# A change to a kernel

A Trainium2 kernel in raw Bass. Each change is traced through the code before it is run; then its result is given, and at the end why.

## The inputs

From the reference program:

~~~python
kernel_name = 'mk_early_fusion_embed_d4_tok_img768_r4_b00562'
~~~

The reference program's inputs, by name, type and shape:

~~~text
x: float32 [16, 3, 84, 84]
x_txt: int32 [16, 77]
L0_tok_conv_w: float32 [192, 3, 16, 16]
L0_tok_conv_b: float32 [192]
L0_tok_pos_table: float32 [1024, 192]
L0_txt_token_embeddings: float32 [50257, 192]
L0_attn_position_embeds: float32 [511, 192]
L0_attn_Wq: float32 [4, 48, 192]
L0_attn_Wk: float32 [4, 48, 192]
L0_attn_bk: float32 [768]
L0_attn_Wv: float32 [4, 48, 48]
L0_attn_bv: float32 [192]
L0_attn_r_kernel: float32 [192, 12, 64]
L0_attn_r_w_bias: float32 [12, 64]
L0_attn_r_r_bias: float32 [12, 64]
L0_attn_Wo: float32 [192, 192]
L0_attn_bo: float32 [192]
L0_attn_gamma: float32 [192]
L0_attn_beta: float32 [192]
L0_ffn_slots: float32 [64, 192]
L0_ffn_scale: float32 [64]
L0_ffn_fc1_weight: float32 [64, 192, 768]
L0_ffn_fc1_bias: float32 [64, 768]
L0_ffn_fc2_weight: float32 [64, 768, 192]
L0_ffn_fc2_bias: float32 [64, 192]
L0_ffn_norm_weight: float32 [192]
L1_attn_ln1_g: float32 [192]
L1_attn_ln1_b: float32 [192]
L1_attn_in_proj_w: float32 [192, 768]
L1_attn_conv_w: float32 [384, 4]
L1_attn_conv_b: float32 [384]
L1_attn_out_proj_w: float32 [384, 192]
L1_attn_ln2_g: float32 [192]
L1_attn_ln2_b: float32 [192]
L1_attn_qkv_w: float32 [192, 576]
L1_attn_qkv_b: float32 [576]
L1_attn_attn_proj_w: float32 [192, 192]
L1_attn_attn_proj_b: float32 [192]
L1_attn_ln3_g: float32 [192]
L1_attn_ln3_b: float32 [192]
L1_attn_ffn1_w: float32 [192, 768]
L1_attn_ffn1_b: float32 [768]
L1_attn_ffn2_w: float32 [768, 192]
L1_attn_ffn2_b: float32 [192]
L1_ffn_router_w: float32 [8, 192]
L1_ffn_w1: float32 [8, 512, 192]
L1_ffn_w2: float32 [8, 192, 512]
L2_attn_w_q: float32 [192, 768]
L2_attn_w_k: float32 [192, 768]
L2_attn_w_v: float32 [192, 768]
L2_attn_w_o: float32 [768, 192]
L2_attn_b_o: float32 [192]
L2_ffn_in_weight: float32 [768, 192]
L2_ffn_in_bias: float32 [768]
L2_ffn_out_weight: float32 [768, 192]
L3_attn_W_qkv: float32 [192, 576]
L3_attn_b_qkv: float32 [576]
L3_ffn_router_w: float32 [8, 192]
L3_ffn_w1: float32 [8, 192, 768]
L3_ffn_b1: float32 [8, 768]
L3_ffn_w2: float32 [8, 768, 192]
L3_ffn_b2: float32 [8, 192]
~~~

## The kernel

This version passes the check below. Parts that the changes do not touch are left out, as marked.

~~~python
from contextlib import ExitStack, contextmanager
import numpy as np
import concourse.bass as bass
from concourse import mybir
F32 = mybir.dt.float32
I32 = mybir.dt.int32
ACT = mybir.ActivationFunctionType
ALU = mybir.AluOpType
AX = mybir.AxisListType
NB = 16
T = 102
NPATCH = 25
D = 192
KD = 96
GB = 4
# ... lines 16 to 21 left out
FF = 768
FT = FF // 128
NSLOT = 64
# ... lines 25 to 28 left out
KCONV = 4
RING = 4
QUADS = 16
NREL = 2 * T - 1
# ... lines 33 to 39 stand in the diff
XRING, WRING, YRING, HRING = 7, 5, 4, 2
POS_PAIRS = ((0, 1), (3, 4), (2, 6), (5, 9), (7, 8), (10, 11))
MARKS = tuple(range(8))
W0_LOADS = 16 * (12 + 3 + 7)
# ... lines 44 to 48 left out
class Count:
# ... lines 50 to 77 left out
    def loop(self, engine, times):
# ... lines 79 to 82 left out
        with engine.Fori(0, times) as i:
# ... lines 84 to 87 left out
def build(nc, t, out, scratch, flat, notes):
    rows_in = nc.dram_tensor("rows_in", (T * NB, 2 * TILE), F32, kind="Internal").ap()
    rows_out = nc.dram_tensor("rows_out", (2 * T * NB + TILES * TILE, D), F32, kind="Internal").ap()
    ctx = ExitStack()
    with ctx:
        def sb(name, shape, dt=F32):
            return ctx.enter_context(nc.sbuf_tensor(name, shape, dt))
        sem = {}
        def signal(*names):
            for name in names:
                sem[name] = ctx.enter_context(nc.semaphore(name))
        KZ = sb("KZ", [128, 2, 6, TG])
# ... lines 100 to 107 stand in the diff
        X1 = sb("X1", [T, GB, D])
        XT = sb("XT", [KD, 2, TG])
        QT = sb("QT", [128, 6, TG])
        PB = [sb(f"PB{j}", [T, 4, T]) for j in range(2)]
# ... lines 112 to 119 stand in the diff
        PB.append(ON[1][:, 0:4 * T].rearrange("p (h t) -> p h t", h=4))
        per_slot = lambda buf: buf[:].rearrange("p h t -> p (h t)")[:, 0:GB * NSLOT].rearrange(
            "p (b s) -> p b s", b=GB)
        LG4, CW, DW = per_slot(PT[0]), per_slot(PB[1]), per_slot(PT[1])
        DP = PB[0][0:NSLOT, :, :]
        Y2 = [ON[j][0:NSLOT, 0:D] for j in range(2)]
# ... lines 126 to 137 stand in the diff
                   for js in (range(XRING), range(XRING, XRING + 2)))
        YO = [flat_ht[:, HRING * FF + j * D:HRING * FF + (j + 1) * D] for j in range(YRING)]
        HG = [flat_ht[:, j * FF:(j + 1) * FF] for j in range(HRING)]
        ONEHOT = [buf[0:T, 0:NB * TILE].rearrange("p (b s) -> p b s", b=NB) for buf in (V, flat_ht)]
        WORTH = AREA[0:T, 0:PICKS * 2 * TILES].rearrange("p (j n) -> p j n", j=PICKS)
        REACHED = AREA[0:T, PICKS * 2 * TILES:PICKS * (3 * TILES + 1)].rearrange("p (j n) -> p j n", j=PICKS)
        HIGH = flat_kt[0:T, 0:PICKS * TILES].rearrange("p (j n) -> p j n", j=PICKS)
        XS = [V[:].rearrange("p (b d) -> p b d", b=NB), SLOTS[0:T, 0:NB * D].rearrange("p (b d) -> p b d", b=NB)]
        YB = [WM[0:T, c * NB * D:(c + 1) * NB * D].rearrange("p (b d) -> p b d", b=NB) for c in range(2)]
        def second_weights(n):
            return WM[:, 0:NE * n * D].rearrange("p (e w) -> p e w", e=NE)
        def first_weights(r, n):
            c = r * (FF + FF // 2)
            return SLOTS[:, c:c + n], SLOTS[:, c + n:c + n + n // 2]
        XND = [XN, ON[0][:, 0:GB * D].rearrange("p (b d) -> p b d", b=GB)]
        SL, SL2 = ON[0][0:NSLOT, D:2 * D], ON[1][0:NSLOT, D:2 * D]
        ident = sb("ident", [128, 128])
# ... lines 155 to 173 left out
        WT8 = AREA[0:NE, 2 * NB * T:3 * NB * T].rearrange("p (b t) -> p b t", b=NB)
# ... lines 175 to 187 left out
        def area():
            at = [0]
            def piece(parts, *shape):
                n = int(np.prod(shape))
                ap = AREA[0:parts, at[0]:at[0] + n]
                at[0] += n
                assert at[0] <= 13620
                if len(shape) == 2:
                    ap = ap.rearrange("p (a b) -> p a b", a=shape[0])
                elif len(shape) == 3:
                    ap = ap.rearrange("p (a b c) -> p a b c", a=shape[0], b=shape[1])
                return ap
# ... lines 200 to 208 left out
        POS = [a0(T, HEADS, T) for _ in range(2)]
        patchT = HT[:, :, 0:NB * NPATCH].rearrange("p k (b n) -> p k b n", b=NB)
# ... lines 211 to 228 left out
        wf1, bf1, wf2, bf2 = a1(KD, 2, FF), a1(128, FT), a1(128, FT, D), a1(T, D)
# ... lines 230 to 232 left out
        wq2, wk2, wv2 = a2(KD, 2, FF), a2(KD, 2, FF), a2(KD, 2, FF)
        wo2, bo2 = a2(128, 6, D), a2(T, D)
        wi2, bi2, wu2 = a2(KD, 2, FF), a2(128, FT), a2(128, FT, D)
        wqkv3, bqk3, bv3 = a2(KD, 2, 3 * D), a2(KD, 4), a2(T, D)
        decay = a2(T, T)
        rt3, bb1, bb2 = a2(KD, 2, NE), a2(128, NE, FT), a2(NE, D)
# ... lines 239 to 247 left out
        signal("patches_loaded", "ids_loaded", "words_loaded", "w0_loaded", "w1_loaded", "w2_loaded",
# ... lines 249 to 257 left out
               "probs_in", "probs_ready",
               "sums_ready",
               "exp_ready",
# ... lines 261 to 268 stand in the diff
               "attn0_done", "attn1_done",
               "router_ready", "out_ready", "out_stored")
        block = ctx.enter_context(nc.Block())
        def head(buf, h, per_tile, dk, cols):
            unit, j = h // HPU, h % HPU
            p = (unit % per_tile) * (128 // per_tile)
            return buf[p:p + dk, (unit // per_tile) * HPU + j, cols]
        def cols(bb):
            return slice(bb * T, (bb + 1) * T)
# ... lines 278 to 286 left out
        def by_head(dv):
            width = 32 if dv == 16 else dv
            return V[:, 0:GB * HEADS * width].rearrange("p (h d) -> p h d", d=width)
# ... lines 290 to 292 left out
        def _(sp):
            at = Count("sp", notes)
            def load(dst, src, name):
                sp.dma_start(dst, src).then_inc(sem[name], at.one(name, 16))
            sp.sem_inc(sem["pr_stored"], at.one("pr_stored", 32))
            at.one("pos_used")
            load(patchT, t["patchT"], "patches_loaded")
            load(convT, t["convT"], "patches_loaded")
            load(posE[:, 0, :], t["pos_rows"], "patches_loaded")
            load(posE[:, 1, :], t["conv_b"], "patches_loaded")
            sp.wait_ge(sem["w0_cleared"], 3)
            for g in range(4):
                rows = slice((g % 2) * 48, (g % 2) * 48 + 48)
                for w, name in ((wq0, "Wq"), (wk0, "Wk")):
                    tiles = w[rows, g // 2, :].rearrange("p (j two d) -> p j two d", j=HPU, two=2)
                    load(tiles[:, :, g % 2, :], t[name][g].rearrange("i (j d) -> i j d", j=HPU), "w0_loaded")
                load(wv0[rows, g // 2, (g % 2) * 48:(g % 2) * 48 + 48], t["Wv"][g], "w0_loaded")
            load(rker, t["r_kernel"].rearrange("(k p) n -> p k n", p=KD), "w0_loaded")
            load(posT, t["posT"].rearrange("(k p) n -> p k n", p=KD), "w0_loaded")
            load(wo0, t["Wo"], "w0_loaded")
            for dst, name in ((rw0, "r_w_bias"), (rr0, "r_r_bias"), (bk0, "bk"), (bv0, "bv"), (bo0, "bo"),
                              (gamma0, "gamma"), (beta0, "beta")):
# ... lines 315 to 332 stand in the diff
                    sp.wait_ge(sem["pr_ready"], at.take("pr_ready"))
                    for r0, r1 in ROW_PARTS:
                        sp.dma_start(here[r0:r1], PR[r0:r1].rearrange("p h n -> p (h n)")
                                     ).then_inc(sem["pr_stored"], at.one("pr_stored", 16))
                    sp.wait_ge(sem["pr_stored"], at.now("pr_stored"))
                    if bb < 2:
                        sp.wait_ge(sem["pos_used"], at.now("pos_used"))
                    else:
                        sp.wait_ge(sem["pos_used"], at.take("pos_used"))
                    row = HEADS * NREL
                    for r0, r1 in ROW_PARTS:
                        shifted = bass.AP(tensor=flat.tensor,
                                          offset=(g * GB + bb) * (T * row) + (T - 1) + r0 * (row - 1),
                                          ap=[[row - 1, r1 - r0], [NREL, HEADS], [1, T]])
                        sp.dma_start(POS[bb % 2][r0:r1], shifted).then_inc(sem[f"pos_loaded{bb % 2}"], 16)
                for _ in range(2):
                    at.one("pos_used")
            def load_area(pieces, name):
# ... lines 351 to 360 stand in the diff
                       (g1, "ln_g", 0), (b1, "ln_b", 0), (bv1, "v1_b", 0), (bp1, "proj1_b", 0),
                       (bf1, "ffn1_b", 0), (bf2, "ffn2_b", 0)), "w1_loaded")
# ... lines 363 to 370 stand in the diff
                for g in range(NG):
                    sp.wait_ge(sem["rows_ready"], at.take("rows_ready"))
                    for c0, c1, to in ((0, D, 0), (TILE, D, D)):
                        for p0, p1 in ROW_PARTS:
                            there = rows_in.rearrange("(t b) d -> t b d", b=NB)[p0:p1, g * GB:(g + 1) * GB, to:to + c1 - c0]
                            sp.dma_start(there, XS[layer][p0:p1, g * GB:(g + 1) * GB, c0:c1]
                                         ).then_inc(sem["rows_stored"], 16)
                sp.wait_ge(sem["rows_stored"], at.take("rows_stored", STORED))
            def load_experts(w1, n):
                sp.wait_ge(sem["experts_known"], at.take("experts_known"))
                for i in range(TILES):
                    r = i % WRING
                    if i >= WRING:
                        sp.wait_ge(sem[f"expert_used{r}"], at.take(f"expert_used{r}"))
                    e = sp.value_load(EXPERTS[0:1, i:i + 1], min_val=0, max_val=NE - 1)
                    rows = w1[bass.ds(e, 1)].rearrange("o p k f -> (o p k) f")
                    all_rows, half_rows = first_weights(r, n)
                    sp.dma_start(all_rows, rows[0:128, 0:n]).then_inc(sem[f"expert_in{r}"], 16)
                    for j in range(2):
                        sp.dma_start(half_rows[64 * j:64 * j + 64, :], rows[128:192, j * (n // 2):(j + 1) * (n // 2)]
# ... lines 391 to 394 left out
            def load_outputs():
                for r in range(YRING):
                    sp.wait_ge(sem[f"scattered{r}"], at.take(f"scattered{r}", 16 * len(range(r, TILES, YRING))))
                for c in range(2):
                    half = rows_out[c * T * NB:(c + 1) * T * NB].rearrange("(t b) d -> t b d", b=NB)
                    for p0, p1 in ROW_PARTS:
                        sp.dma_start(YB[c][p0:p1], half[p0:p1]).then_inc(sem["y_loaded"], 16)
            sp.wait_ge(sem["attn1_done"], 1)
# ... lines 403 to 409 left out
            sp.wait_ge(sem["moe_done"], 1)
            sp.dma_start(second_weights(FT), t["m3w2"].rearrange("e p f d -> p e (f d)")
                         ).then_inc(sem["second_loaded"], 16)
            store_rows(1)
            load_experts(t["m3w1"], FF)
            load_outputs()
            with at.loop(sp, NG) as g:
                sp.wait_ge(sem["out_ready"], at.take("out_ready"))
                for p0, p1 in ROW_PARTS:
                    sp.dma_start(out[p0:p1, bass.ds(g * GB, GB), :], H[p0:p1, bass.ds(g * GB, GB), :]
                                 ).then_inc(sem["out_stored"], at.one("out_stored", 16))
            sp.wait_ge(sem["out_stored"], 2 * 16 * NG)
        @block.gpsimd
        def _(pool):
# ... lines 424 to 430 left out
            step(pool.memset(ident[:], 0.0))
            step(pool.affine_select(out=ident[:], in_=ident[:], compare_op=ALU.not_equal, fill=1.0, base=0,
# ... lines 433 to 439 left out
            for b in range(NB):
                pool.indirect_dma_start(H[NPATCH:, b, :], None, t["words"],
                                        bass.IndirectOffsetOnAxis(ap=IDS[:, b:b + 1], axis=0),
                                        bounds_check=VOCAB - 1, oob_is_err=False
                                        ).then_inc(sem["words_loaded"], 16)
            pool.memset(V[:], 0.0)
# ... lines 446 to 452 left out
            def power(half, rows=T, width=GB):
                pool.wait_ge(sem["power_in"], at.take("power_in"))
                pool.tensor_tensor(RS[0:rows, 0:width], VE[0:rows, 0:width], expo[0:rows, half, 0:width],
                                   ALU.pow).then_inc(sem["power_out"], at.one("power_out"))
            power(1, NSLOT, 1)
            def powers(n):
                for _ in range(n):
                    power(0)
            def probabilities():
                for n in range(UNITS):
                    pool.wait_ge(sem["sums_ready"], at.take("sums_ready"))
                    p = PB[n % 3][:, 0:HPU, :]
                    scale = RCU[:, n % 3, 0:HPU].unsqueeze(2).to_broadcast([T, HPU, T])
# ... lines 466 to 471 left out
            for half in range(2):
                pool.memset(KZ[64 - 64 * half:128 - 64 * half, half, :, :], 0.0
# ... lines 474 to 477 left out
                probabilities()
                powers(1)
            dispatch_powers()
# ... lines 481 to 493 stand in the diff
                           allow_small_or_imprecise_dtypes=True))
            step(pool.tensor_scalar(WITHIN, WITHIN, 1.0 / TILE, -1.0, ALU.mult, ALU.add))
            pool.affine_select(out=BEFORE, in_=ones[0:T, 0:T], compare_op=ALU.is_ge, fill=0.0, base=-1,
# ... lines 497 to 507 left out
            def gate(place):
                for c in range(CT3):
                    pool.wait_ge(sem["gate_ready"], at.take("gate_ready"))
                    pool.tensor_tensor(QT[:, CT3 * place + c, :], HT[:, c, :], HT[:, 3 + c, :], ALU.mult
# ... lines 512 to 531 left out
            def expert_rows(loads):
                pool.wait_ge(sem["places_ready"], at.take("places_ready"))
                pool.tensor_tensor(WORTH[:, :, TILES:2 * TILES], HIGH, GATES.unsqueeze(2).to_broadcast([T, PICKS, TILES]),
                                   ALU.mult).then_inc(sem["gates_ready"], 1)
                def gather(i):
                    pool.indirect_dma_start(XG[i % XRING], None, rows_in,
                                            bass.IndirectOffsetOnAxis(ap=TOKEN[:, i:i + 1], axis=0),
# ... lines 539 to 545 left out
                for i in range(TILES):
                    pool.wait_ge(sem["y_ready"], at.take("y_ready"))
                    pool.indirect_dma_start(rows_out, bass.IndirectOffsetOnAxis(ap=TARGET[:, i:i + 1], axis=0),
# ... lines 549 to 569 left out
        def _(dve):
# ... lines 571 to 578 left out
            def full(k):
                dve.wait_ge(sem[f"bank_full{k}"], at.take(f"bank_full{k}"))
                return psum[k]
# ... lines 582 to 584 left out
            def free(ins, k):
                ins.then_inc(sem[f"bank_free{k}"], at.one(f"bank_free{k}"))
                dve.wait_ge(sem[f"bank_free{k}"], at.now(f"bank_free{k}"))
# ... lines 588 to 1023 left out
        def _(act):
# ... lines 1025 to 1028 left out
            def full(k):
                act.wait_ge(sem[f"bank_full{k}"], at.take(f"bank_full{k}"))
                return psum[k]
            def free(ins, k):
                give(ins, f"bank_free{k}")
# ... lines 1034 to 1071 left out
            def attention(scale, pos=None):
                for s in range(STEPS):
# ... lines 1074 to 1081 left out
                    if 0 <= s - 2 < UNITS:
                        k = at.bank(TBANKS)
                        src = full(k)[0:T, 0:TU].rearrange("p (h t) -> p h t", h=HPU)
                        free(activation(PT[s % 2][:, 0:HPU, :], src, ACT.Copy), k)
# ... lines 1086 to 1093 left out
            free(activation(slT[:], src, ACT.Copy), k)
            act.wait_ge(sem["w0_loaded"], W0_LOADS)
            for p in range(6):
                k = at.bank(TBANKS)
                free(activation(RT[:, p, :], full(k)[:, 0:NREL], ACT.Copy), k)
            with at.loop(act, NG) as g:
# ... lines 1100 to 1105 left out
                def pos_rows():
                    act.wait_ge(sem["pr_stored"], at.now("pr_ready") * 32 + 32)
                    for h0, h1 in POS_PAIRS:
                        k = at.bank(XBANKS)
                        src = full(k)[0:T, 0:2 * NREL].rearrange("p (h n) -> p h n", h=2)
                        free(activation(PR[:, h0:h1 + 1:h1 - h0, 0:NREL], src, ACT.Copy), k)
# ... lines 1112 to 1120 left out
            with at.loop(act, NG // 2) as i:
                for g in (2 * i, 2 * i + 1):
# ... lines 1123 to 1125 left out
                    k = at.bank(TBANKS)
                    src = full(k)[0:NSLOT, 0:TG].rearrange("p (b t) -> p b t", b=GB)
                    free(activation(CT[:, bass.ds(g * GB, GB), :], src, ACT.Copy), k)
                    k = at.bank(TBANKS)
# ... lines 1130 to 1148 stand in the diff
            act.wait_ge(sem["w1_loaded"], 16 * W1_LOADS)
            act.wait_ge(sem["padded"], 1)
            with at.loop(act, NG) as g:
                turned(XT, g1[:, 0, :], b1[:, 0, :])
                for c in range(CT3):
                    act.wait_ge(sem["gated"], at.take("gated"))
                    k = at.bank(TBANKS)
                    free(activation(HT[:, 3 + c, :], full(k)[:, 0:TG], ACT.Silu), k)
                    act.wait_ge(sem["conv_ready"], at.take("conv_ready"))
                    give(activation(HT[:, c, :], HT[:, c, :], ACT.Silu), "gate_ready")
            with at.loop(act, NG) as g:
# ... lines 1160 to 1163 left out
                for j in range(3):
                    k = at.bank(XBANKS)
                    src = full(k)[:, 0:TG]
                    for u in range(UPB):
                        rows = slice(32 * u, 32 * u + 32)
                        last = activation(KALL[rows, 3 * u + j, :], src[rows], ACT.Identity,
                                          bias=bqk1[rows, 3 + j:4 + j])
                    free(last, k)
                attention(0.25)
            with at.loop(act, NG) as g:
                turned(XT, g1[:, 2, :], b1[:, 2, :])
                hidden(FT, ACT.Gelu, lambda m: bf1[:, m:m + 1])
# ... lines 1176 to 1183 left out
            with at.loop(act, NG) as g:
                turned(XT)
                for p in range(6):
                    k = at.bank(XBANKS)
                    free(activation(QT[:, p, :], full(k)[:, 0:TG], ACT.Copy), k)
                for p in range(6):
                    k = at.bank(XBANKS)
                    src = full(k)[:, 0:TG]
                    activation(KZ[0:64, 0, p, :], src[0:64], ACT.Copy)
                    free(activation(KZ[64:128, 1, p, :], src[64:128], ACT.Copy), k)
                attention(0.125)
            with at.loop(act, NG) as g:
                turned(XT)
                hidden(FT, ACT.Gelu, lambda m: bi2[:, m:m + 1])
# ... lines 1198 to 1211 left out
        def _(pe):
# ... lines 1213 to 1217 left out
            def filled(ins, k):
                ins.then_inc(sem[f"bank_full{k}"], at.one(f"bank_full{k}"))
                return k, at.now(f"bank_full{k}")
# ... lines 1221 to 1277 left out
            def attention(dk, per_tile, dv, wo, v_moved, pos=None, whole=False):
                pt_moved, o_moved = {}, {}
                for s in range(STEPS):
# ... lines 1281 to 1297 left out
                    if 0 <= n < UNITS:
# ... lines 1299 to 1304 left out
                        for j in range(HPU):
                            h = HPU * unit + j
                            row, rows, tile, _ = av_place(dv, h)
# ... lines 1308 to 1352 left out
            with at.loop(pe, NG) as g:
                xt()
                v_moved = []
                for first in range(0, GB, 2):
                    k, p = claim(OBANKS)
                    for bb in (first, first + 1):
                        for part in range(2):
                            c = (bb - first) * D + part * KD
                            last = pe.matmul(p[0:T, c:c + KD], XT[:, part, cols(bb)], wv0[:, part, :],
                                             start=True, stop=True)
                            say_taken(last)
                    v_moved.append(filled(last, k))
                def project(w):
                    out = []
                    for p6 in range(6):
                        k, p = claim(XBANKS)
                        part, c = p6 // 3, (p6 % 3) * 128
                        out.append(filled(pe.matmul(p[:, 0:TG], w[:, part, c:c + 128], XT[:, part, :],
                                                    start=True, stop=True), k))
                    return out
                def pos(bb):
                    for pair in POS_PAIRS:
                        k, p = claim(XBANKS)
                        for j, h in enumerate(pair):
                            last = pe.matmul(p[0:T, j * NREL:(j + 1) * NREL], head(QR, h, 2, 64, cols(bb)),
                                             head(RT, h, 2, 64, slice(0, NREL)), start=True, stop=True)
                        filled(last, k)
# ... lines 1380 to 1385 left out
            with at.loop(pe, NG // 2):
                for x in XND:
# ... lines 1388 to 1392 left out
                    filled(last, k)
# ... lines 1394 to 1397 left out
                    for bb in range(GB):
                        last = pe.transpose(psum[k][0:NSLOT, cols(bb)], LG4[:, bb, :], ident[0:T, 0:T])
# ... lines 1400 to 1403 left out
                    for bb in range(GB):
                        last = pe.transpose(p[0:NSLOT, cols(bb)], CW[:, bb, :], ident[0:T, 0:T])
                    filled(last, k)
                    pe.wait_ge(sem["slot_in"], at.take("slot_in"))
                    k, p = claim(TBANKS)
                    pe.sem_inc(sem["tensor_passed"], 1)
                    for bb in range(GB):
# ... lines 1411 to 1448 stand in the diff
                hidden_in[q] = []
                for part in range(2):
                    k, p = claim(SBANKS)
                    for f in range(3):
# ... lines 1453 to 1459 stand in the diff
            def turn_outputs(q):
                moved(slot_out[q])
                k, p = claim(OBANKS)
                for part in range(2):
# ... lines 1464 to 1473 stand in the diff
                if q > 0:
                    out_of_slots(q - 1)
                if q < QUADS:
# ... lines 1477 to 1481 left out
            for s in range(NB + 1):
                if s < NB:
                    k, p = claim(XBANKS)
                    for part in range(2):
                        last = pe.transpose(p[0:NSLOT, part * KD:(part + 1) * KD], Y2T[:, part, :, s],
                                            ident[0:KD, 0:KD])
                    y2[s] = filled(last, k)
                if s >= 1:
# ... lines 1490 to 1496 left out
                    if b % 2:
                        filled(last, kk)
# ... lines 1499 to 1502 left out
            def convolution_in():
                at.first_banks()
                xt()
                for c in range(CT3):
                    k, p = claim(SBANKS)
                    filled(product(p[:, 0:TG], two(win1, c * 128, (c + 1) * 128)), k)
                    k, p = claim(TBANKS)
                    filled(product(p[:, 0:TG], two(win1, INNER + c * 128, INNER + (c + 1) * 128)), k)
# ... lines 1511 to 1522 left out
            with at.loop(pe, NG) as g:
                xt()
                qk = []
                for dst in range(6):
                    k, p = claim(XBANKS)
                    qk.append(filled(product(p[:, 0:TG], two(wqk1, dst * 128, (dst + 1) * 128)), k))
# ... lines 1529 to 1560 left out
            def experts(n, layer):
                per, w2 = n // 128 // 2, second_weights(n // 128)
                turns, hidden, used = {}, {}, []
                pe.wait_ge(sem["second_loaded"], 16 * (layer + 1))
                pe.wait_ge(sem["experts_known"], at.take("experts_known"))
                def say_used(ins):
                    if used:
                        ins.then_inc(sem[f"expert_used{used.pop()}"], 1)
# ... lines 1569 to 1618 left out
            with at.loop(pe, NG) as g:
# ... lines 1620 to 1626 left out
                for bb in range(GB):
                    for c in range(0, FF, 2 * D):
                        k, p = claim(OBANKS)
                        v_moved.append(filled(product(p[0:T, 0:2 * D], token_rows(XT, bb, wv2, c, c + 2 * D)), k))
                moved(*qk[-2:])
                attention(64, 2, 64, wo2, v_moved[-2:], whole=True)
            with at.loop(pe, NG) as g:
                xt()
                mlp(FT, wi2, lambda part: XT[:, part, :], wu2)
            with at.loop(pe, NG) as g:
                xt()
                qk = []
                for dst in range(4):
                    k, p = claim(XBANKS)
                    qk.append(filled(product(p[0:KD, 0:TG], two(wqkv3, dst * KD, (dst + 1) * KD)), k))
# ... lines 1642 to 1644 left out
                for bb in range(GB):
                    last = product(p[0:T, cols(bb)], [(KT[0:KD, part, cols(bb)], QT[0:KD, part, cols(bb)])
                                                      for part in range(2)])
                moved(*v_moved, filled(last, k))
                pairs(lambda bb: [(PT[0][:, bb, :], V[:, bb * D:(bb + 1) * D])])
# ... lines 1650 to 1653 left out
            for first in range(0, NB, 4):
                k, p = claim(TBANKS)
                for j in range(4):
                    last = pe.transpose(p[0:NE, cols(j)], E1[1][:, first + j, :], ident[0:T, 0:T])
                w_moved.append(filled(last, k))
            moved(*w_moved[-2:])
            tables()
            for first in range(0, NB, 2):
# ... lines 1662 to 1664 left out
                filled(last, k)
            experts(FF, 1)
def laid_out(i):
    a = {k: np.asarray(v) for k, v in i.items()}
    rows = lambda v, n=T: np.ascontiguousarray(np.broadcast_to(v, (n,) + v.shape))
    per128 = lambda v: v.reshape(-1, 128).T
    side = 32
    n5 = 5
    frac = np.arange(0.0, 1.0 - 1e-06, 1.0 / n5, dtype=np.float32)
    bins = np.searchsorted(np.arange(1.0 / side, 1.0, 1.0 / side, dtype=np.float32), frac, side="right")
    pos_ids = (bins[:, None] * side + bins).reshape(-1)
    x = a["x"][:, :, :80, :80].reshape(NB, 3, n5, 16, n5, 16)
    patches = x.transpose(1, 3, 5, 0, 2, 4).reshape(KP // 128, 128, NB, NPATCH).transpose(1, 0, 2, 3)
    ids = a["x_txt"].T
    qkv_b = a["L1_attn_qkv_b"]
    far = np.arange(T)[None, :] - np.arange(T)[:, None]
    decay = np.where(far >= 0, np.float32(0.99) ** far.astype(np.float32), np.float32(0)).astype(np.float32)
# ... lines 1682 to 1687 stand in the diff
        "convT": a["L0_tok_conv_w"].reshape(D, KP).T.reshape(KP // 128, 128, D).transpose(1, 0, 2),
        "pos_rows": a["L0_tok_pos_table"][pos_ids], "conv_b": rows(a["L0_tok_conv_b"], NPATCH),
        "ids": ids, "words": a["L0_txt_token_embeddings"],
        "Wq": a["L0_attn_Wq"], "Wk": a["L0_attn_Wk"], "Wv": a["L0_attn_Wv"],
        "r_kernel": tiled(a["L0_attn_r_kernel"].reshape(D, FF)),
        "posT": a["L0_attn_position_embeds"][1:1 + NREL].T, "Wo": spread16(a["L0_attn_Wo"]),
        "r_w_bias": per128(tiled(a["L0_attn_r_w_bias"].reshape(1, -1))), "r_r_bias": per128(tiled(a["L0_attn_r_r_bias"].reshape(1, -1))),
        "bk": per128(tiled(a["L0_attn_bk"][None])), "bv": rows(a["L0_attn_bv"]), "bo": rows(a["L0_attn_bo"]),
        "gamma": rows(a["L0_attn_gamma"]), "beta": rows(a["L0_attn_beta"]),
# ... lines 1697 to 1705 stand in the diff
        "conv1_b": per128(a["L1_attn_conv_b"]),
        "ln_g": np.stack([a[f"L1_attn_ln{n}_g"].reshape(2, KD) for n in (1, 2, 3)]).transpose(2, 0, 1),
        "ln_b": np.stack([a[f"L1_attn_ln{n}_b"].reshape(2, KD) for n in (1, 2, 3)]).transpose(2, 0, 1),
        "qk1_b": qkv_b[:2 * D].reshape(2, UPB, HPU, 16).transpose(0, 1, 3, 2),
        "v1_b": rows(qkv_b[2 * D:]), "proj1_b": rows(a["L1_attn_attn_proj_b"]),
        "ffn1_b": per128(a["L1_attn_ffn1_b"]), "ffn2_b": rows(a["L1_attn_ffn2_b"]),
        "router1": a["L1_ffn_router_w"].T.reshape(2, KD, NE).transpose(1, 0, 2),
        "m1w1": in_rows(a["L1_ffn_w1"].transpose(0, 2, 1), KD), "m1w2": in_rows(a["L1_ffn_w2"].transpose(0, 2, 1), 128),
        "q2": tiled(a["L2_attn_w_q"]), "k2": tiled(a["L2_attn_w_k"]), "v2": a["L2_attn_w_v"], "o2": a["L2_attn_w_o"],
        "o2_b": rows(a["L2_attn_b_o"]), "in2": a["L2_ffn_in_weight"].T, "in2_b": per128(a["L2_ffn_in_bias"]),
        "up2": a["L2_ffn_out_weight"],
        "qkv3": a["L3_attn_W_qkv"], "qk3_b": a["L3_attn_b_qkv"][:2 * D].reshape(4, KD).T,
        "v3_b": rows(a["L3_attn_b_qkv"][2 * D:]), "decay": decay,
        "router3": a["L3_ffn_router_w"].T, "m3w1": in_rows(a["L3_ffn_w1"], KD), "m3w2": in_rows(a["L3_ffn_w2"], 128),
        "m3b1": a["L3_ffn_b1"].reshape(NE, FT, 128).transpose(2, 0, 1), "m3b2": a["L3_ffn_b2"],
    }
    return {k: np.ascontiguousarray(v) for k, v in t.items()}
# ... lines 1723 to 1730 left out
def kernel(**inputs):
# ... lines 1732 to 1740 left out
    return np.ascontiguousarray(r.results[0]["out_h"].transpose(1, 0, 2))
~~~

## The check

Each version is built for the chip and then run in the instruction-level simulator with its race detector on. The run must end, and the outputs must be finite and agree with the reference within bounds. A version can fail by a data race, a semaphore race, a deadlock, NaN or inf, wrong values, a read of memory that it has not written, or a refusal by the build. The simulator fills memory that was never written with NaN and refuses most reads of bytes that still belong to an earlier tile.

## Change 1, to the kernel above

~~~diff
--- before.py
+++ after.py
@@ -33,7 +33,9 @@
 VOCAB = 50257
 KP = 768
 EPS = 1e-5
-YTC = 2 * (NSLOT * NB + NB)
+YTC = 3 * NSLOT // 2 * NB + 2 * NB
+PAIR = 3 * FF
+QRING = 2
 TILE = 128
 PICKS = 2 * NB
 TILES = (2 * NB * T + NE * (TILE - 1)) // TILE
@@ -100,8 +102,8 @@
         KT, HT = KZ[:, 0, :, :], KZ[:, 1, :, :]
         KALL = KZ[:].rearrange("p a k t -> p (a k) t")
         V = sb("V", [T, GB * HEADS * 64])
-        WM = sb("WM", [128, RING * (2 * FF + FT * D)])
-        SLOTS = sb("SLOTS", [128, YTC + 2 * NSLOT * NB + NB * T])
+        WM = sb("WM", [128, 10752])
+        SLOTS = sb("SLOTS", [128, 5760])
         AREA = sb("AREA", [128, 13620])
         H = sb("H", [T, NB, D])
         XN = sb("XN", [T, GB, D])
@@ -112,8 +114,9 @@
         PT = [sb(f"PT{j}", [T, 4, T]) for j in range(2)]
         ON = [sb(f"ON{j}", [T, FF]) for j in range(2)]
         OT = [sb(f"OT{j}", [128, 6, T]) for j in range(2)]
-        YTB = SLOTS[0:KD + 1, 0:YTC].rearrange("p (k c) -> p k c", k=2)
-        YT = YTB[0:KD, :, 0:NSLOT * NB].rearrange("p k (s b) -> p k s b", s=NSLOT)
+        YTF, YTH = SLOTS[:, 0:NSLOT * NB + NB], SLOTS[:, NSLOT * NB + NB:YTC]
+        YTS = [buf[:, 0:n * NB].rearrange("p (s b) -> p s b", s=n) for buf, n in ((YTF, NSLOT), (YTH, NSLOT // 2))]
+        BIAS, PICK = V[0:NSLOT, 0:FF], V[0:NSLOT, FF:FF + 32 * NSLOT]
         Y2T = SLOTS[0:KD, YTC:YTC + 2048].rearrange("p (k s b) -> p k s b", k=2, s=NSLOT)
         XA = SLOTS[0:T, 0:NB * D].rearrange("p (b d) -> p b d", b=NB)
         CT = SLOTS[0:NSLOT, YTC + 2048:YTC + 2048 + NB * T].rearrange("p (b t) -> p b t", b=NB)
@@ -126,12 +129,22 @@
         flat_of = lambda buf, parts, c0, c1: buf[0:parts].rearrange("p k t -> p (k t)")[:, c0:c1]
         HR = flat_of(QT, 128, 0, FF)
         YR = flat_of(QT, 128, FF, FF + D)
-        HS = HT[:, :, 0:128]
-        quad1 = lambda buf: buf.rearrange("p (r k f) -> p r k f", r=RING, k=2)
-        quad2 = lambda buf: buf.rearrange("p (r f d) -> p r f d", r=RING, f=FT)
-        mid, end = RING * 2 * FF, RING * (2 * FF + FT * D)
-        S1 = [quad1(WM[0:KD + 1, 0:mid]), quad1(AREA[0:KD + 1, 0:mid])]
-        S2 = [quad2(WM[:, mid:end]), quad2(AREA[:, mid:end])]
+        HS = HT.rearrange("p k t -> p (k t)")[:, 0:FT * 128].rearrange("p (k t) -> p k t", k=FT)
+        def pairs_at(buf, c):
+            return [buf[:, c + PAIR * h:c + PAIR * (h + 1)] for h in range(2)]
+        W1P = [pairs_at(buf, 0) for buf in (WM, AREA)]
+        W2P = [pairs_at(buf, 2 * PAIR) for buf in (WM, AREA)]
+        def second_of(j, r):
+            return W2P[j][r // 2][:, (r % 2) * FT * D:(r % 2 + 1) * FT * D]
+        def load_first(engine, q):
+            for h in range(2):
+                engine.dma_start(W1P[q % QRING][h], t["fc1"][2 * q + h]).then_inc(sem[f"fc1_loaded{q % QRING}"], 16)
+        def load_second(engine, q):
+            for h in range(2):
+                src = t["fc2"][2 * q + h]
+                engine.dma_start(W2P[q % QRING][h], src).then_inc(sem[f"fc2_loaded{q % QRING}"], 16)
+        def fills_of(j):
+            return len(range(j, QUADS, QRING))
         flat_kt = KT.rearrange("p k t -> p (k t)")
         flat_ht = HT.rearrange("p k t -> p (k t)")
         XG, XTG = ([flat_kt[:, 2 * TILE * j:2 * TILE * (j + 1)] for j in js]
@@ -261,8 +274,7 @@
                "pr_ready", "pr_stored", "pos_loaded0", "pos_loaded1", "pos_used",
                "conv_ready", "gate_ready", "gated",
                "slot_in", "yt_ready", "yt_padded",
-               "fc1_loaded0", "fc1_loaded1", "fc2_loaded0", "fc2_loaded1",
-               "fc1_used0", "fc1_used1", "fc2_used0", "fc2_used1",
+               "bias_loaded", *(f"{w}_{x}{j}" for w in ("fc1", "fc2") for x in ("loaded", "used") for j in range(QRING)),
                "rows_ready", "rows_stored", "mask_ready", "experts_known", "places_ready", "gates_ready",
                "onehot_ready", "tokens_known", "targets_known", "tables_ready", "second_loaded",
                "y_ready", "y_loaded", "moe_done", "halves_cleared",
@@ -315,18 +327,8 @@
                 load(dst, t[name], "w0_loaded")
             for dst, name in ((SL, "slots"), (slS, "slot_scale"), (nw0, "norm_weight"), (fb2, "fc2_bias"), (rt1, "router1")):
                 load(dst if name == "slots" else dst[:], t[name], "slots_loaded")
-            def fill_quad(q):
-                half, four = q % 2, slice(RING * q, RING * q + RING)
-                if q >= 2:
-                    sp.wait_ge(sem[f"fc1_used{half}"], q // 2)
-                sp.dma_start(S1[half][0:KD], t["fc1"][four, 0:KD].rearrange("s p k f -> p s k f")
-                             ).then_inc(sem[f"fc1_loaded{half}"], 16)
-                sp.dma_start(S1[half][KD:KD + 1, :, 0, :], t["fc1"][four, KD:KD + 1, 0].rearrange("s p f -> p s f")
-                             ).then_inc(sem[f"fc1_loaded{half}"], 16)
-                if q < 2:
-                    sp.dma_start(S2[half], t["fc2"][four].rearrange("s p f d -> p s f d")
-                                 ).then_inc(sem[f"fc2_loaded{half}"], 16)
-            fill_quad(0)
+            load_first(sp, 0)
+            load_second(sp, 0)
             with at.loop(sp, NG) as g:
                 for bb in range(GB):
                     here = scratch[bass.ds(g * GB + bb, 1)].rearrange("o t n -> (o t) n")
@@ -351,10 +353,15 @@
                 for dst, src, p in pieces:
                     load(dst, t[src].rearrange("(k p) n -> p k n", p=p) if p else t[src], name)
             sp.wait_ge(sem["attn0_done"], 1)
-            for q in range(1, QUADS):
-                fill_quad(q)
-            sp.wait_ge(sem["fc1_used1"], QUADS // 2)
-            sp.wait_ge(sem["fc2_used1"], QUADS // 2)
+            load(BIAS, t["fc1_bias"], "bias_loaded")
+            for q in range(1, QRING):
+                load_first(sp, q)
+                load_second(sp, q)
+            for q in range(QRING, QUADS):
+                sp.wait_ge(sem[f"fc1_used{q % QRING}"], q // QRING)
+                load_first(sp, q)
+            sp.wait_ge(sem["fc1_used1"], fills_of(1))
+            sp.wait_ge(sem["fc2_used1"], fills_of(1))
             sp.wait_ge(sem["area_cleared"], 1)
             load_area(((win1, "in_proj", KD), (wout1, "out_proj", 128), (wqkv1, "qkv1", KD), (wp1, "proj1", 0),
                        (wf1, "ffn1", KD), (wf2, "ffn2", 128), (cw1, "conv1_w", 0), (cb1, "conv1_b", 0),
@@ -363,8 +370,8 @@
             for q in range(2):
                 for u in range(UPB):
                     load(bqk1[32 * u:32 * u + 16, 3 * q:3 * q + 3], t["qk1_b"][q, u], "w1_loaded")
-            sp.wait_ge(sem["fc1_used0"], QUADS // 2)
-            sp.wait_ge(sem["fc2_used0"], QUADS // 2)
+            sp.wait_ge(sem["fc1_used0"], fills_of(0))
+            sp.wait_ge(sem["fc2_used0"], fills_of(0))
             sp.dma_start(second_weights(I1 // 128), t["m1w2"].rearrange("e p f d -> p e (f d)")
                          ).then_inc(sem["second_loaded"], 16)
             def store_rows(layer):
@@ -481,13 +488,15 @@
             probabilities()
             powers(1)
             pool.wait_ge(sem["attn0_done"], 1)
-            pool.memset(YTB[0:KD, :, NSLOT * NB:], 0.0).then_inc(sem["yt_padded"], 1)
-            pool.memset(YTB[KD:KD + 1, 0, :], 1.0).then_inc(sem["yt_padded"], 1)
-            pool.wait_ge(sem["yt_padded"], 2)
+            for buf, n in ((YTF, NSLOT), (YTH, NSLOT // 2)):
+                pool.memset(buf[:, n * NB:(n + 1) * NB], 0.0).then_inc(sem["yt_padded"], 1)
             with at.loop(pool, NG - 1):
                 dispatch_powers()
-            pool.wait_ge(sem["fc1_used1"], QUADS // 2)
-            pool.wait_ge(sem["fc2_used1"], QUADS // 2)
+            pool.wait_ge(sem["yt_padded"], 2)
+            pool.tensor_copy(PICK.rearrange("p (s c) -> p s c", s=NSLOT), ident[0:NSLOT, 0:NSLOT].unsqueeze(2).to_broadcast([NSLOT, NSLOT, 32])
+                             ).then_inc(sem["yt_padded"], 1)
+            pool.wait_ge(sem["fc1_used1"], fills_of(1))
+            pool.wait_ge(sem["fc2_used1"], fills_of(1))
             step(pool.iota(STEPS34, pattern=[[1, TILES + 1]], base=0, channel_multiplier=0,
                            allow_small_or_imprecise_dtypes=True))
             step(pool.iota(WITHIN, pattern=[[1, TILE]], base=0, channel_multiplier=0,
@@ -1130,19 +1139,20 @@
                     src = full(k)[0:T, 0:GB * NSLOT].rearrange("p (b s) -> p b s", b=GB)
                     free(activation(DW, src, ACT.Copy), k)
                     k = at.bank(XBANKS)
-                    src = full(k)[0:KD, :].rearrange("p (k b s) -> p k s b", k=2, b=GB)
-                    activation(YT[:, 0, :, bass.ds(g * GB, GB)], src[:, 0], ACT.Copy)
-                    free(activation(YT[:, 1, :, bass.ds(g * GB, GB)], src[:, 1], ACT.Copy), k)
+                    there = full(k)
+                    src = [there[:, c:c + GB * n].rearrange("p (b s) -> p s b", b=GB)
+                           for c, n in ((0, NSLOT), (GB * NSLOT, NSLOT // 2))]
+                    activation(YTS[0][:, :, bass.ds(g * GB, GB)], src[0], ACT.Copy)
+                    free(activation(YTS[1][:, :, bass.ds(g * GB, GB)], src[1], ACT.Copy), k)
                     mark("yt_ready")
             for q in range(QUADS):
                 for c0, c1 in ((0, 512), (512, FF)):
                     k = at.bank(TBANKS)
                     free(activation(HR[:, c0:c1], full(k)[:, 0:c1 - c0], ACT.Gelu), k)
-                if 1 <= q < QUADS - 1:
-                    half, four = (q + 1) % 2, slice(RING * (q + 1), RING * (q + 2))
-                    act.wait_ge(sem[f"fc2_used{half}"], (q + 1) // 2)
-                    act.dma_start(S2[half], t["fc2"][four].rearrange("s p f d -> p s f d")
-                                  ).then_inc(sem[f"fc2_loaded{half}"], 16)
+                ahead = q + QRING - 1
+                if QRING <= ahead < QUADS:
+                    act.wait_ge(sem[f"fc2_used{ahead % QRING}"], ahead // QRING)
+                    load_second(act, ahead)
             for b in range(NB):
                 k = at.bank(XBANKS)
                 free(activation(Y2[b % 2], full(k)[0:NSLOT, 0:D], ACT.Copy), k)
@@ -1411,38 +1421,44 @@
                         last = pe.transpose(p[0:T, bb * NSLOT:(bb + 1) * NSLOT], DP[:, bb, :], ident[0:NSLOT, 0:NSLOT])
                     moved(filled(last, k))
                     k, p = claim(XBANKS)
-                    for part in range(2):
-                        for bb in range(GB):
-                            c = (part * GB + bb) * NSLOT
-                            last = pe.matmul(p[0:KD, c:c + NSLOT], x[:, bb, part * KD:(part + 1) * KD], DW[:, bb, :],
-                                             start=True, stop=True)
+                    for bb in range(GB):
+                        c = bb * NSLOT
+                        pe.matmul(p[:, c:c + NSLOT], x[:, bb, 0:128], DW[:, bb, :], start=True, stop=True)
+                    for bb in range(GB):
+                        c = GB * NSLOT + bb * NSLOT // 2
+                        for j in range(2):
+                            last = pe.matmul(p[64 * j:64 * j + 64, c:c + NSLOT // 2], x[:, bb, 128:D],
+                                             DW[:, bb, j:NSLOT:2], start=True, stop=True)
                     y_moved = filled(last, k)
             last_bank = y_moved[0]
             pe.wait_ge(sem[f"bank_free{last_bank}"], at.now(f"bank_full{last_bank}") + 1)
-            def slots_product(o, n, piece, used=None):
-                for m in range(n):
-                    for r in range(RING):
-                        last = pe.matmul(o[32 * r:32 * r + 32, :], *piece(r, m), start=m == 0, stop=m == n - 1)
-                        if used and m == 0 and r == 0:
-                            last.then_inc(sem[used], 1)
-                return last
             def into_slots(q):
-                half = q % 2
-                pe.wait_ge(sem[f"fc1_loaded{half}"], 32 * (q // 2 + 1))
-                rows = (KD + 1, KD)
+                j = q % QRING
+                pe.wait_ge(sem[f"fc1_loaded{j}"], 32 * (q // QRING + 1))
                 for c0, c1 in ((0, 512), (512, FF)):
                     k, p = claim(TBANKS)
-                    filled(slots_product(p[:, 0:c1 - c0], 2, lambda r, m: (
-                        YTB[0:rows[m], m, NB * (RING * q + r):NB * (RING * q + r) + 32],
-                        S1[half][0:rows[m], r, m, c0:c1])), k)
+                    o = p[:, 0:c1 - c0]
+                    for r in range(RING):
+                        s = RING * q + r
+                        pe.matmul(o[32 * r:32 * r + 32], YTF[:, NB * s:NB * s + 32],
+                                  W1P[j][r // 2][:, r % 2 * FF + c0:r % 2 * FF + c1], start=True, stop=False)
+                    for r in range(RING):
+                        s, rows = RING * q + r, slice(64 * (r % 2), 64 * (r % 2) + 64)
+                        pe.matmul(o[32 * r:32 * r + 32], YTH[rows, NB * (s // 2):NB * (s // 2) + 32],
+                                  W1P[j][r // 2][rows, 2 * FF + c0:2 * FF + c1], start=False, stop=False)
+                    filled(pe.matmul(o, PICK[:, 128 * q:128 * q + 128], BIAS[:, c0:c1], start=False, stop=True), k)
             def out_of_slots(q):
-                half = q % 2
-                pe.wait_ge(sem[f"fc2_loaded{half}"], 16 * (q // 2 + 1))
+                j = q % QRING
+                pe.wait_ge(sem[f"fc2_loaded{j}"], 32 * (q // QRING + 1))
                 moved(*hidden_in[q])
                 k, p = claim(OBANKS)
-                used = f"fc1_used{(q + 1) % 2}" if q + 1 < QUADS else None
-                slot_out[q] = filled(slots_product(p[:, 0:D], FT, lambda r, f: (
-                    HS[:, f, 32 * r:32 * r + 32], S2[half][:, r, f, :]), used), k)
+                for f in range(FT):
+                    for r in range(RING):
+                        last = pe.matmul(p[32 * r:32 * r + 32, 0:D], HS[:, f, 32 * r:32 * r + 32],
+                                         second_of(j, r)[:, f * D:(f + 1) * D], start=f == 0, stop=f == FT - 1)
+                        if q + 1 < QUADS and f == 0 and r == 0:
+                            last.then_inc(sem[f"fc1_used{(q + 1) % QRING}"], 1)
+                slot_out[q] = filled(last, k)
             def turn_hidden(q):
                 hidden_moved = [(k, at.now(f"bank_full{k}")) for k in TBANKS]
                 moved(*hidden_moved)
@@ -1453,7 +1469,7 @@
                         last = pe.transpose(p[:, f * 128:(f + 1) * 128],
                                             HR[:, (3 * part + f) * 128:(3 * part + f + 1) * 128], ident[:])
                         if part == 0 and f == 0 and q > 0:
-                            last.then_inc(sem[f"fc2_used{(q - 1) % 2}"], 1)
+                            last.then_inc(sem[f"fc2_used{(q - 1) % QRING}"], 1)
                         if part == 0 and f == 1 and q == 0:
                             last.then_inc(sem["fc1_used0"], 1)
                     hidden_in[q].append(filled(last, k))
@@ -1464,10 +1480,11 @@
                     last = pe.transpose(p[0:KD, part * 128:(part + 1) * 128], YR[:, part * KD:(part + 1) * KD],
                                         ident[:])
                     if part == 0 and q == QUADS - 1:
-                        last.then_inc(sem[f"fc2_used{q % 2}"], 1)
+                        last.then_inc(sem[f"fc2_used{q % QRING}"], 1)
                 return filled(last, k)
             hidden_in, slot_out = {}, {}
-            pe.wait_ge(sem["yt_padded"], 2)
+            pe.wait_ge(sem["yt_padded"], 3)
+            pe.wait_ge(sem["bias_loaded"], 16)
             for q in range(QUADS + 1):
                 if q < QUADS:
                     into_slots(q)
@@ -1682,6 +1699,10 @@
     tiled = lambda v: v.reshape(-1, 2, 2, HPU, 64).transpose(0, 1, 3, 2, 4).reshape(v.shape)
     spread16 = lambda w: np.pad(w.reshape(HEADS // 4, 4, 16, D), ((0, 0), (0, 0), (0, 16), (0, 0))
                                 ).reshape(HEADS // 4, 128, D).transpose(1, 0, 2)
+    def first_slots(w):
+        full = w[:, 0:128].reshape(NSLOT // 2, 2, 128, FF).transpose(0, 2, 1, 3).reshape(NSLOT // 2, 128, 2 * FF)
+        half = w[:, 128:].reshape(NSLOT // 2, 128, FF)
+        return np.concatenate([full, half], 2)
     in_rows = lambda v, p: v.reshape(v.shape[0], -1, p, v.shape[2]).transpose(0, 2, 1, 3)
     t = {
         "patchT": patches,
@@ -1697,9 +1718,9 @@
         "slots": a["L0_ffn_slots"], "slot_scale": a["L0_ffn_scale"][:, None],
         "norm_weight": rows(a["L0_ffn_norm_weight"]),
         "fc2_bias": a["L0_ffn_fc2_bias"].reshape(NSLOT, 2, KD).transpose(2, 1, 0),
-        "fc1": np.concatenate([in_rows(a["L0_ffn_fc1_weight"], KD),
-                               np.stack([a["L0_ffn_fc1_bias"], np.zeros((NSLOT, FF), np.float32)], 1)[:, None]], 1),
-        "fc2": in_rows(a["L0_ffn_fc2_weight"], 128),
+        "fc1": first_slots(a["L0_ffn_fc1_weight"]), "fc1_bias": a["L0_ffn_fc1_bias"],
+        "fc2": a["L0_ffn_fc2_weight"].reshape(NSLOT // 2, 2, FT, 128, D).transpose(0, 3, 1, 2, 4).reshape(
+            NSLOT // 2, 128, 2 * FT * D),
         "in_proj": a["L1_attn_in_proj_w"], "out_proj": a["L1_attn_out_proj_w"], "qkv1": a["L1_attn_qkv_w"],
         "proj1": spread16(a["L1_attn_attn_proj_w"]), "ffn1": a["L1_attn_ffn1_w"], "ffn2": a["L1_attn_ffn2_w"],
         "conv1_w": a["L1_attn_conv_w"].reshape(CT3, 128, KCONV).transpose(1, 0, 2),
~~~

### Trace

1. The hunks, in order.
   - Constants: YTC = 3*32*16+32 = 1568, PAIR = 2304, QRING = 2.
   - WM [128,10752] and SLOTS [128,5760] get literal widths.
   - YTF, YTH, YTS replace YTB and YT in SLOTS. BIAS and PICK are placed in V.
   - HS becomes a dense view of HT. W1P and W2P, with loader helpers, replace S1 and S2.
   - Semaphores: `bias_loaded` is new, and the fc names are generated.
   - sp: `fill_quad` becomes `load_first` and `load_second`, plus a BIAS load.
   - pool: pads are cleared on two buffers and PICK is built, so `yt_padded` reaches 3.
   - act: the YT evacuation splits 128/64, and fc2 prefetch uses `ahead`.
   - pe: dispatch splits 128+64, and `into_slots` uses full, half and bias matmuls. `out_of_slots` is written inline.
   - Host: fc1, fc1_bias and fc2 layouts.

2. Sizes. Old WM was 4*(1536+1152) = 10752 and old SLOTS 2080+2048+1632 = 5760, so there is no growth. YTF is 0:1040, YTH 1040:1568, Y2T 1568:3616, CT 3616:5248. Expert weights end at 5*1152 = 5760. W1P takes 0:4608 and W2P 4608:9216, inside both WM and AREA. PICK ends at V column 2816 of 3072. All of it fits.

3. Is the moved Y2T or CT hit by XA at 0:3072? The old Y2T at 2080:4128 overlapped XA as well, and CT starts at 3616, beyond 3072. The new layout adds no XA overlap with CT. Other SLOTS users in left-out lines cannot be checked.

4. fc1 layout. `full` sets partition to feature 0..127 and column to (s%2)*768+n. `half` sets partition to 64*(s%2)+i for feature 128+i. For q=5, r=3: s=23, pair 11 = 2*5+1, column base 768, rows 64:128. The code uses `W1P[j][r // 2]`, `r % 2 * FF`, and rows from `64 * (r % 2)`. YTH row 64*j+i at column 16*(s//2) is written from `DW[:, bb, j:NSLOT:2]`, giving slot 2*(s//2)+j. These match. The last reads for s=63 are YTF 1008:1040 and YTH 496:528, which end exactly in the cleared pads.

5. fc2 is [32,128,2,6,192] flattened to 2304, and `second_of` picks (r%2)*1152+f*192. It matches. HS keeps shape [128,6,128] over flat columns 0:768, so every user of that name follows.

6. Bias. PICK[p,32s+c] is ident[p,s]. Columns 128q..128q+127 choose slots 4q..4q+3 for output rows 32r+c. K is 64, and the values are right. PICK is built after waiting on `yt_padded` 2; PE waits for 3 and for `bias_loaded` 16. Both writers of V first wait on attn0_done, and their columns 0:768 and 768:2816 are disjoint.

7. V was zeroed once, and `by_head(16)` reserves 32 columns per head. Do BIAS and PICK dirty the pads for L1 attention? They do, with finite numbers. "proj1" goes through `spread16`, whose pad rows are zero, so these columns add 0. Numbers are unharmed on the printed lines.

8. Semaphores. fc1_used1 is incremented in `out_of_slots` for q=0,2,..,14, making 8. fc1_used0 gets one in turn_hidden(0) and seven for q=1,3,..,13, making 8; `fills_of` is 8 for both. sp for q=2 waits fc1_used0>=1, which comes after into_slots(0). fc2_used0 and fc2_used1 both end at 8 (turn_hidden 1..15 and turn_outputs(15)). act runs ahead=2 at q=1 through ahead=15 at q=14; the q=1 trip waits fc2_used0>=1 from turn_hidden(1). Each fill posts 2*16, and the waits are 32*(q//2+1): 32 first, 128 for q=6, 256 last. A refill is issued only after the release of the earlier one. No counter hangs or can be met by mixed increments.

9. Dispatch bank. Full outputs use columns 0:256 and halves 256:384. Halves write partitions 0:64 and 64:128 as different column tiles, both with K=102, hence one row tile. Each group starts and stops by itself, so bit clearing harms nothing. The act reads of [128,64,4] and [128,32,4] fit.

10. `into_slots` accumulation bits. Four `start=True` matmuls clear and set quadrants 0..3 separately; the halves add, and the bias adds over all four. Numerically this is a proper chain.

11. Which rows of the array do those matmuls use? The first four have K=128. Then the halves run with `rows = slice(64 * (r % 2), ...)`: r=0 on array rows 0:64 to quadrant 0, r=1 on 64:128 to quadrant 1, r=2 on 0:64 to quadrant 2, r=3 on 64:128 to quadrant 3. Next comes `pe.matmul(o, PICK[...], BIAS[...])` with K=64 on rows 0:64, output to all 128 partitions. Everything goes to the single bank `p`.

12. Does queue order on PE close that? The Trainium skill's PSUM page says different row tiles cannot access one PSUM bank at the same time and that software must keep them apart. It measured a collision between row tiles of one tiling mode in one bank and quadrant. The r=3 half (rows 64:128, quadrant 3) and the bias matmul (rows 0:64, quadrants 0..3) are neighbours on disjoint rows and overlap in quadrant 3. No wait or full-height matmul stands between them. The measured case has equal tile shapes; these are 64x32 and 64x128, so the measurement does not cover the exact pair, but the general rule does.

13. Could such alternation already exist in the passing lines? `POS_PAIRS` pairs heads (2,6) and (5,9). With row position (unit%2)*64 and HPU=3, each pair stays on one row tile: units 0 and 2, or 1 and 3. Expert half rows sit at 64*j with `per` equal to half the hidden tiles, which fits one j per bank, though the matmul lines are left out. The old slot product used K=97 and 96, both full height. The printed lines show no two half-height row tiles sharing a bank, so nothing printed clears the new pattern.

14. Weighing. Layouts, counts, pads and bias values close. The open place is the alternating row tiles and the bias matmul in one bank, repeated for both column ranges in all 16 quads, without an intervening wait. It is met in the first into_slots(0). The forecast is a PSUM bank conflict, with doubt about whether the checker covers unequal tile shapes.

Verdict before the run: it fails with a data race (chance of passing: 36 in 100).

### Result

The version passed the check.

## Why change 1 passed

A near version deadlocked:

~~~text
DeadlockException: Deadlock detected!
simulate(): machine quiescent with 26 timeline(s) still parked — deadlock:
  core 0 I-11095: parked on SemWait { wait: SyncWait { sync_type: semaphore, id: 113, ant_name: Some("bank_free6"), wait_mode: sem_ge_reg, wait_value: None, wait_reg: Some("PE_tmp_11092") }, receive_overhead_ns: 29 }
  core 0 I-18629: parked on SemWait { wait: SyncWait { sync_type: semaphore, id: 112, ant_name: Some("bank_full6"), wait_mode: sem_ge_reg, wait_value: None, wait_reg: Some("Activation_tmp_7618") }, receive_overhead_ns: 4 }
[cut]
~~~

From that version to this one:

~~~diff
--- before.py
+++ after.py
@@ -1140,5 +1140,6 @@
                     free(activation(DW, src, ACT.Copy), k)
                     k = at.bank(XBANKS)
-                    src = [full(k)[:, c:c + GB * n].rearrange("p (b s) -> p s b", b=GB)
+                    there = full(k)
+                    src = [there[:, c:c + GB * n].rearrange("p (b s) -> p s b", b=GB)
                            for c, n in ((0, NSLOT), (GB * NSLOT, NSLOT // 2))]
                     activation(YTS[0][:, :, bass.ds(g * GB, GB)], src[0], ACT.Copy)
~~~

The riskiest place is the Activation evacuation of the dispatch bank. PE fills it once: four 64-slot products and eight 32-slot products for a group end in one `y_moved = filled(last, k)`, one increment of that bank's `bank_full`. Activation now needs two views of it. `full(k)` is not a plain lookup: it issues `act.wait_ge(sem[f"bank_full{k}"], at.take(...))`, and by its use each `take` moves the expected count on by one.

This version calls it once, `there = full(k)`, and slices `there` twice. One fill meets one wait, then one `free` on the last read.

The near version has `full(k)` inside a list comprehension over two pieces, so it waits twice for one fill. The second wait needs a further fill of the bank. PE must claim the bank again for that, and the claim needs the `free` that stands behind the blocked wait. The message fits: one instruction waits on `bank_full6` with an `Activation_tmp` register, the other on `bank_free6` with a `PE_tmp` register. That bank 6 is the bank of this evacuation is likely, since the message names no source line.

The deciding rule comes from the code: one `full` for each `filled`. Elsewhere, the refill counts (8 releases for each fc ring slot, 32 for each load) and the pads hold as the trace recounted them.

The trace in hindsight. Step 14 and the verdict went wrong as a forecast; steps 11 and 12 describe the code and the page correctly. The forecast took `rows = slice(64 * (r % 2), 64 * (r % 2) + 64)` followed by `pe.matmul(o, PICK[...], BIAS[...])` as a conflict the check would report. Step 12 itself noted that the measured collision had row tiles of one tiling mode, then step 14 let the general rule carry the verdict. The Trainium skill's PSUM page says that different row tiles must not access one bank at the same time; the simulator's pass does not settle that, and no chip run of this pair is shown.

Step 9 passed over the place that the near version broke. It checked that "the act reads of [128,64,4] and [128,32,4] fit" but never counted calls of `full(k)` against `filled`. The printed helper and `there = full(k)` show the one-to-one count before any run. Step 8 counted only the fc semaphores, so its "No counter hangs" was wider than its work. Its own numbers, the layouts of steps 2 and 4 and the bias columns of step 6 recount correctly.

To carry over. When an evacuation is split into several views of one PSUM bank, count the calls of any helper that also waits, comprehensions included, against the fills of that bank. A row-tile overlap between matmuls of unequal tile shapes, which a skill page's general rule warns about but its measured case does not cover, is a chip question to record separately from what the check will report.
